# A change to a kernel

A Trainium2 kernel in raw Bass. Each change is traced through the code before it is run; then its result is given, and at the end why.

## The inputs

From the reference program:

~~~python
kernel_name = 'mk_vit_tower_d1_tok_img768_r4_7ef2d5'
~~~

The reference program's inputs, by name, type and shape:

~~~text
x: float32 [64, 224, 224, 3]
L0_tok_W: float32 [768, 192]
L0_tok_b: float32 [192]
L0_attn_W_A: float32 [192, 12]
L0_attn_W_V: float32 [192, 192]
L0_attn_W_proj: float32 [192, 192]
L0_attn_b_proj: float32 [192]
L0_ffn_slot_params: float32 [192, 8, 4]
L0_ffn_scale: float32 []
L0_ffn_W_down: float32 [8, 192, 24]
L0_ffn_b_down: float32 [8, 24]
L0_ffn_W_up: float32 [8, 24, 192]
L0_ffn_b_up: float32 [8, 192]
~~~

## The kernel

This version passes the check below. Parts that the changes do not touch are left out, as marked.

~~~python
import numpy as np
from contextlib import ExitStack
import concourse.bass as bass
from concourse import mybir
from concourse.alu_op_type import AluOpType as ALU
F32 = mybir.dt.float32
ACT = mybir.ActivationFunctionType
AX = mybir.AxisListType
IMAGES, SIDE, PATCH, COLORS = 64, 224, 16, 3
GRID = SIDE // PATCH
TOK = GRID * GRID
HALF = TOK // 2
QTR = HALF // 2
DIM = 192
CH = DIM // 2
PIX = PATCH * COLORS
PDIM = PATCH * PIX
KQ = PDIM // 128
HEADS = 12
HD = DIM // HEADS
GI = 8
GROUPS = IMAGES // GI
GROWS = GI * GRID
QI = 4
NE, NP = 8, 4
SLOTS = NE * NP
HID = DIM // 8
LN_EPS, L2_EPS = 1e-5, 1e-6
VECTOR_LINKS = 33
def tables():
    j = np.arange(HALF)[:, None]
    k_even, k_odd = 2 * np.arange(QTR), 2 * np.arange(QTR) + 1
    def cos_sin(tokens, cos_k, sin_k):
        w = 2 * np.pi / TOK
        return np.cos(w * tokens * cos_k), np.sin(w * tokens * sin_k)
    k = np.concatenate([k_even, k_odd])
    even_c, even_s = cos_sin(j, k_even[None], k_even[None])
    even_s[:, 0] = (-1.0) ** j[:, 0]
    odd_c, odd_s = cos_sin(j, k_odd[None], k_odd[None])
    forward = np.stack([np.concatenate([even_c, even_s], 1), np.concatenate([odd_c, odd_s], 1)], 1)
    t = np.arange(TOK)
    inv_c, inv_s = cos_sin(t[None], k[:, None], k[:, None])
    weight = np.where(k == 0, 1.0, 2.0)[:, None] / TOK
    inv_c, inv_s = inv_c * weight, inv_s * weight
    inv_s[0] = (-1.0) ** t / TOK
    inverse = np.stack([inv_c, inv_s], 1)
    all_c, all_s = cos_sin(t[:, None], k[None], k[None])
    own_s = all_c.copy()
    own_s[:, 0] = (-1.0) ** t
    heads = np.stack([all_c, own_s, -all_s], 1) / TOK
    heads = heads.reshape(2, HALF, 3, HALF).transpose(1, 0, 2, 3)
    mask = np.zeros((128, 2, NE, NP))
    one = np.zeros((128, 1))
    for n in range(NE):
        mask[32 * (n % 4):32 * (n % 4) + HID + 1, n // 4, n, :] = 1.0
        one[32 * (n % 4) + HID] = 1.0
    out = {"ident": np.eye(128), "forward": forward, "inverse": inverse, "heads": heads,
           "mask": mask.reshape(128, 2, SLOTS), "one": one}
    return {n: np.ascontiguousarray(a, dtype=np.float32) for n, a in out.items()}
def build(nc, x, tok_W, tok_b, W_A, W_V, W_proj, b_proj, slot_params, scale, W_down, b_down, W_up,
          b_up, t_ident, t_forward, t_inverse, t_heads, t_mask, t_one, out):
    ctx = ExitStack()
    with ctx:
        def sb(name, shape):
            return ctx.enter_context(nc.sbuf_tensor(name, shape, F32))
        def sem(name):
            return ctx.enter_context(nc.semaphore(name))
# ... lines 68 to 73 left out
        w_tok = sb("w_tok", [128, KQ, DIM])
        b_tok = sb("b_tok", [GROWS, DIM])
        w_a = sb("w_a", [CH, 2, 32])
        w_v = sb("w_v", [CH, 2, DIM])
# ... lines 78 to 87 left out
        b_dn = sb("b_dn", [128, 2])
        x_raw = [sb(f"x_raw{i}", [GROWS, PATCH, GRID // 2 * PIX]) for i in range(2)]
        x_pat = [sb(f"x_pat{i}", [GROWS, PDIM]) for i in range(2)]
        x_t = [sb(f"x_t{i}", [128, KQ, GROWS]) for i in range(2)]
        h_rows = sb("h_rows", [GROWS, GRID, DIM])
        h = sb("h", [HALF, 2, GI, DIM])
        h1 = sb("h1", [HALF, 2, GI, DIM])
# ... lines 95 to 104 left out
        z_t = [sb(f"z_t{i}", [HALF, 2, 128]) for i in range(2)]
        coef = [sb(f"coef{i}", [HALF, 4, QI, HEADS]) for i in range(2)]
        v_own = [sb(f"v_own{i}", [HALF, 2, DIM]) for i in range(2)]
        v_cross = [sb(f"v_cross{i}", [HALF, 2, DIM]) for i in range(2)]
# ... lines 109 to 115 left out
        d_t = [sb(f"d_t{i}", [HALF, 2, 128]) for i in range(2)]
        c_s = [sb(f"c_s{i}", [HALF, 2 * QI, SLOTS]) for i in range(2)]
        c_e = [sb(f"c_e{i}", [HALF, 2 * QI, SLOTS]) for i in range(2)]
        c_n = [sb(f"c_n{i}", [HALF, 2 * QI, SLOTS]) for i in range(2)]
        c_m = sb("c_m", [HALF, 2, 3, 2 * QI])
        c_t = [sb(f"c_t{i}", [128, 2, HALF]) for i in range(2)]
        xs = [sb(f"xs{i}", [128, DIM]) for i in range(2)]
        xs_t = sb("xs_t", [CH, 2, GI, NE, NP])
        hid = sb("hid", [128, 2, GI * NP])
        hid1 = sb("hid1", [128, 2, GI * NP])
        hid_blk = sb("hid_blk", [128, 2, GI, NE, NP])
        y_blk = [sb(f"y_blk{i}", [128, QI, DIM]) for i in range(2)]
        o_sb = [sb(f"o_sb{i}", [HALF, 2, QI, DIM]) for i in range(2)]
        bank = [ctx.enter_context(nc.psum_tensor(f"bank{i}", [128, 512], F32)) for i in range(8)]
        TR, HB, P = bank[0:2], bank[2:4], bank[4:8]
        s_embed = sem("s_embed")
        s_const = sem("s_const")
        s_zero = sem("s_zero")
        s_pool = sem("s_pool")
        s_ready = sem("s_ready")
        s_x = [sem(f"s_x{i}") for i in range(2)]
        s_pat = sem("s_pat")
        s_tr = sem("s_tr")
        s_xt = sem("s_xt")
        s_tok = sem("s_tok")
        s_rows = sem("s_rows")
        s_h = sem("s_h")
        s_var = sem("s_var")
        s_rstd = sem("s_rstd")
        s_xln = sem("s_xln")
        s_sd = sem("s_sd")
        s_A = sem("s_A")
        s_spec = sem("s_spec")
        s_zp = sem("s_zp")
        s_za = sem("s_za")
        s_zv = sem("s_zv")
        s_B = sem("s_B")
        s_v = sem("s_v")
        s_u = sem("s_u")
        s_E = sem("s_E")
        s_mix = sem("s_mix")
        s_D = sem("s_D")
# ... lines 158 to 186 left out
        s_vl = sem("s_vl")
        x_v = x.rearrange("b (i r) (s w) c -> s (b i) r (w c)", r=PATCH, s=2)
        out_v = out.rearrange("(q b) (c p) d -> q p c b d", b=QI, p=HALF)
        first = [
            (ident[:, :], t_ident), (w_tok[:, :, :], tok_W.rearrange("(q p) e -> p q e", p=128)),
            (b_tok[:, :], tok_b.rearrange("(o e) -> o e", o=1).to_broadcast([GROWS, DIM])),
        ]
        consts = [
# ... lines 195 to 202 left out
        padded = [(w_a[:, :, 0:HEADS], W_A.rearrange("(s p) e -> p s e", p=CH))]
        for s in range(2):
            padded.append((w_dn[:, s, :, 0:HID], W_down[:, s * CH:(s + 1) * CH, :].rearrange("n p m -> p n m")))
        for n in range(NE):
            at = 32 * (n % 4)
            padded.append((w_up[at:at + HID, n // 4, :], W_up[n]))
            padded.append((w_up[at + HID:at + HID + 1, n // 4, :], b_up[n:n + 1, :]))
            padded.append((b_dn[at:at + HID, n // 4:n // 4 + 1], b_down[n:n + 1, :].rearrange("o m -> m o")))
        N_CONST = 16 * (len(consts) + len(padded))
        block = ctx.enter_context(nc.Block())
        @block.sync
        def _(sp):
            def held(*values):
                return [v if isinstance(v, int) else sp.snap(v) for v in values]
            def load_x(g):
                first_row, out0, out1 = held(g * GROWS, g * GRID - 7, g * GRID)
                for s in range(2):
                    if not isinstance(g, int) or g > 0:
                        sp.wait_ge(s_pat, (out0, out1)[s])
                    sp.dma_start(x_raw[s][:, :, :], x_v[s, bass.ds(first_row, GROWS)]).then_inc(s_x[s], 16)
            def move_h(g):
                sp.wait_ge(s_rows, g * GRID + GRID)
                for b in range(GI):
                    for c in range(2):
                        r0 = b * GRID + c * (GRID // 2)
                        sp.dma_start(h[:, c, b, :], h_rows[r0:r0 + GRID // 2, :, :]).then_inc(s_h, 16)
            def store(g):
                quad0, quad1, out0, out1 = held(g * 2, g * 2 + 1, g * 8 + 4, g * 8 + 8)
                for q in range(2):
                    sp.wait_ge(s_o, (out0, out1)[q])
                    for c in range(2):
                        sp.dma_start(out_v[bass.ds((quad0, quad1)[q], 1), :, c].rearrange("o p b d -> (o p) b d"),
                                     o_sb[q][:, c, :, :]).then_inc(s_out, 16)
            for dst, src in first[:1]:
                sp.dma_start(dst, src).then_inc(s_embed, 16)
            sp.dma_start(x_raw[0][:, :, :], x_v[0, 0:GROWS]).then_inc(s_x[0], 16)
            for dst, src in first[1:]:
                sp.dma_start(dst, src).then_inc(s_embed, 16)
            sp.dma_start(x_raw[1][:, :, :], x_v[1, 0:GROWS]).then_inc(s_x[1], 16)
            for dst, src in consts:
                sp.dma_start(dst, src).then_inc(s_const, 16)
            sp.wait_ge(s_zero, 1)
            for dst, src in padded:
                sp.dma_start(dst, src).then_inc(s_const, 16)
            sp.sem_inc(s_out, 16)
            load_x(1)
            move_h(0)
            with sp.Fori(0, GROUPS - 2) as g:
                load_x(g + 2)
                move_h(g + 1)
# ... lines 253 to 255 left out
            store(GROUPS - 1)
            sp.wait_ge(s_out, 16 + GROUPS * 64)
        @block.gpsimd
        def _(pool):
# ... lines 260 to 269 left out
            def group(g):
                for q in range(2):
                    b4 = slice(q * QI, q * QI + QI)
                    pool.wait_ge(s_var, g * 2 + q + 1)
                    nc.gpsimd.tensor_tensor(sm[:, 1, :, b4], sm[:, 3, :, b4], neg_halves[0:HALF, :, b4],
                                            ALU.pow).then_inc(s_rstd, 1)
                    for b in range(q * QI, q * QI + QI):
                        pool.wait_ge(s_xln, g * GI + b + 1)
                        if b >= 4:
                            pool.wait_ge(s_A, g * GI + b - 3)
                        a = xln[b % 4]
                        nc.gpsimd.tensor_tensor(sumdif[b % 4][:, 0, :], a[:, 0, :], a[:, 1, :], ALU.add)
                        nc.gpsimd.tensor_tensor(sumdif[b % 4][:, 1, :], a[:, 0, :], a[:, 1, :],
                                                ALU.subtract).then_inc(s_sd, 1)
                def roots(q):
                    b4 = slice(q * QI, q * QI + QI)
                    pool.wait_ge(s_var2, g * 2 + q + 1)
                    nc.gpsimd.tensor_tensor(sm[:, 5, :, b4], sm[:, 2, :, b4], halves[0:HALF, :, b4], ALU.pow)
                    nc.gpsimd.tensor_tensor(sm[:, 6, :, b4], sm[:, 3, :, b4], halves[0:HALF, :, b4],
                                            ALU.pow).then_inc(s_root, 1)
                for b in range(GI):
                    pool.wait_ge(s_v, g * GI + b + 1)
                    if b >= 2:
                        pool.wait_ge(s_E, g * GI + b - 1)
                    u, a, c = u_spec[b % 2], v_own[b % 2], v_cross[b % 2]
                    nc.gpsimd.tensor_tensor(u[:, 0, :], a[:, 0, :], c[:, 1, :], ALU.add)
                    nc.gpsimd.tensor_tensor(u[:, 1, :], a[:, 1, :], c[:, 0, :], ALU.add).then_inc(s_u, 1)
                    if b == 6:
                        roots(0)
                roots(1)
            with pool.Fori(0, GROUPS - 1) as g:
                group(g)
            group(GROUPS - 1)
        @block.scalar
        def _(act):
            def x_evac(g, j):
                n = g * GRID + j
                for i in range(2):
                    if i == 0 and (j >= 2 or not isinstance(g, int) or g > 0):
                        act.wait_ge(s_tok, n - 1)
                    act.wait_ge(s_tr, 2 * n + i + 1)
                    nc.scalar.copy(x_t[j % 2][:, 3 * i:3 * i + 3, :],
                                   TR[i][:, 0:3 * GROWS].rearrange("p (q m) -> p q m", q=3)).then_inc(s_xt, 1)
            def spectra(g, b):
                act.wait_ge(s_A, g * GI + b + 1)
                nc.scalar.copy(spec[b][:, :, :],
                               P[b % 2][0:CH, 0:2 * TOK].rearrange("p (s k) -> p s k", s=2)).then_inc(s_spec, 1)
            def two_halves(bk, parts, n):
                return bk[0:parts, 0:2 * n].rearrange("p (c k) -> p c k", c=2)
            def head_step(g, q, step):
                pa, pb = (P[2], P[3]) if q == 0 else (P[0], P[1])
                act.wait_ge(s_zp, g * 10 + head_order("p", q, step) + 1)
                if step == 0:
                    nc.scalar.copy(zh[q][:, :], pa[:, 0:TOK]).then_inc(s_za, 1)
                elif step == 1:
                    nc.scalar.copy(zh_t[q][:, :, :], two_halves(pb, HALF, 128)).then_inc(s_za, 1)
                elif step == 2:
                    act.wait_ge(s_zv, g * 4 + head_order("v", q, 0) + 1)
                    nc.scalar.activation(z_e[q][:, :], pa[:, 0:TOK], ACT.Exp, bias=z_m[:, q, 0:1],
                                         accum_out=z_m[:, q, 1:2]).then_inc(s_za, 1)
                elif step == 3:
                    nc.scalar.copy(z_t[q][:, :, :], two_halves(pb, HALF, 128)).then_inc(s_za, 1)
                else:
                    c = pa[0:HALF, 0:3 * QI * HEADS].rearrange("p (k b h) -> p k b h", k=3, b=QI)
                    nc.scalar.copy(coef[q][:, 0:3, :, :], c)
                    nc.scalar.mul(coef[q][:, 3, :, :], c[:, 2], -1.0).then_inc(s_za, 1)
            def mixed(g, b):
                act.wait_ge(s_E, g * GI + b + 1)
                if b >= 2:
                    act.wait_ge(s_D, g * GI + b - 1)
                nc.scalar.copy(mix_t[b % 2][0:CH, :, :], two_halves(P[2], CH, TOK)).then_inc(s_mix, 1)
            def xn_evac(g, b):
                act.wait_ge(s_X, g * GI + b + 1)
                nc.scalar.copy(xn_t[b % 2][:, :, :], two_halves(P[b % 2], CH, TOK)).then_inc(s_xnt, 1)
            def logits(g, q):
                act.wait_ge(s_L, g * 2 + q + 1)
                nc.scalar.copy(lg[q][:, :], P[2 + q][:, 0:TOK]).then_inc(s_la, 1)
                act.wait_ge(s_lmax, g * 2 + q + 1)
                nc.scalar.activation(d_e[q][:, :], P[2 + q][:, 0:TOK], ACT.Exp, bias=d_m[:, q, 0:1],
                                     accum_out=d_m[:, q, 1:2]).then_inc(s_la, 1)
            def dispatch_evac(g, q):
                act.wait_ge(s_DT, g * 2 + q + 1)
                nc.scalar.copy(d_t[q][:, :, :], two_halves(P[1 + 2 * q], HALF, 128)).then_inc(s_dt, 1)
            def combine_exp(g, q):
                act.wait_ge(s_csub, g * 2 + q + 1)
                nc.scalar.activation(c_e[q][:, :, :], c_s[q][:, :, :], ACT.Exp).then_inc(s_cexp, 1)
            def combine_evac(g, q):
                act.wait_ge(s_CT, g * 2 + q + 1)
                nc.scalar.copy(c_t[q][:, :, :], two_halves(P[q], 128, HALF)).then_inc(s_ct, 1)
            def slots_evac(g, q):
                act.wait_ge(s_XST, g * 2 + q + 1)
                nc.scalar.copy(xs_t[:, :, q * QI:q * QI + QI].rearrange("p s b n m -> p s (b n m)"),
                               two_halves(P[2 + q], CH, 128)).then_inc(s_xst, 1)
            def gelu(g):
                act.wait_ge(s_DN, g + 1)
                for i in range(2):
                    last = nc.scalar.activation(hid[:, i, :], P[2][:, i * 32:i * 32 + 32], ACT.Gelu,
                                                bias=b_dn[:, i:i + 1])
                last.then_inc(s_gelu, 1)
            def y_evac(g, q):
                act.wait_ge(s_UP, g * 2 + q + 1)
                for b in range(QI):
                    at = slice(32 * b, 32 * b + 32)
                    last = nc.scalar.copy(y_blk[q][at, b, :], P[3 - q][at, 0:DIM])
                last.then_inc(s_yb, 1)
            def group(g, tok):
                def embed(j):
                    if tok:
                        x_evac(g + 1, j)
                for j in range(4):
                    embed(j)
                for b in range(4):
                    spectra(g, b)
                embed(4)
                head_step(g, 0, 0)
                spectra(g, 4)
                spectra(g, 5)
                head_step(g, 0, 1)
                spectra(g, 6)
                spectra(g, 7)
                head_step(g, 0, 2)
                embed(5)
                head_step(g, 1, 0)
                head_step(g, 0, 3)
                embed(6)
                head_step(g, 1, 1)
                head_step(g, 0, 4)
                head_step(g, 1, 2)
                embed(7)
                head_step(g, 1, 3)
                embed(8)
                head_step(g, 1, 4)
                embed(9)
                for b in range(GI):
                    mixed(g, b)
                embed(10)
                for b in range(GI):
                    xn_evac(g, b)
                    if b == 3:
                        logits(g, 0)
                        embed(11)
                logits(g, 1)
                dispatch_evac(g, 0)
                combine_exp(g, 0)
                embed(12)
                dispatch_evac(g, 1)
                combine_exp(g, 1)
                slots_evac(g, 0)
                embed(13)
                combine_evac(g, 0)
                slots_evac(g, 1)
                combine_evac(g, 1)
                gelu(g)
                y_evac(g, 0)
                y_evac(g, 1)
            for j in range(GRID):
                x_evac(0, j)
            act.wait_ge(s_const, N_CONST)
            with act.Fori(0, GROUPS - 1) as g:
                group(g, True)
            group(GROUPS - 1, False)
        @block.vector
        def _(dve):
            links = [0]
            def patches(g, j):
                n = g * GRID + j
                s, w = j // 7, j % 7
                if w == 0:
                    dve.wait_ge(s_x[s], 16 * g + 16)
                if j >= 2 or not isinstance(g, int) or g > 0:
                    dve.wait_ge(s_tr, 2 * n - 2)
                nc.vector.tensor_copy(x_pat[j % 2][:, :].rearrange("p (r c) -> p r c", r=PATCH),
                                      x_raw[s][:, :, w * PIX:(w + 1) * PIX]).then_inc(s_pat, 1)
            def rows(g, j):
                dve.wait_ge(s_tok, g * GRID + j + 1)
                nc.vector.tensor_tensor(h_rows[:, j, :], HB[j % 2][0:GROWS, 0:DIM], b_tok[:, :],
                                        ALU.add).then_inc(s_rows, 1)
            def group(g, tok):
                links[0] = 0
                def link(ins):
                    links[0] += 1
                    ins.then_inc(s_vl, 1)
                    dve.wait_ge(s_vl, g * VECTOR_LINKS + links[0])
                def moments(b4, eps_at):
                    me, mo = st[:, :, b4, 1], st[:, :, b4, 4]
                    nc.vector.tensor_tensor(sm[:, 0, :, b4], me, mo, ALU.add)
                    nc.vector.tensor_tensor(sm[:, 4, :, b4], me, mo, ALU.subtract)
                    link(nc.vector.tensor_tensor(sm[:, 2, :, b4], st[:, :, b4, 2], st[:, :, b4, 5], ALU.add))
                    nc.vector.tensor_scalar(sm[:, 0, :, b4], sm[:, 0, :, b4], 0.5, None, ALU.mult)
                    nc.vector.tensor_scalar(sm[:, 2, :, b4], sm[:, 2, :, b4], 1.0 / DIM, None, ALU.mult)
                    link(nc.vector.scalar_tensor_tensor(sm[:, 4, :, b4], sm[:, 4, :, b4], 0.25,
                                                        sm[:, 4, :, b4], ALU.mult, ALU.mult))
                    link(nc.vector.tensor_tensor(sm[:, 2, :, b4], sm[:, 2, :, b4], sm[:, 4, :, b4], ALU.add))
                    return nc.vector.tensor_scalar(sm[:, 3, :, b4], sm[:, 2, :, b4], LN_EPS, None, ALU.add)
                def norm_stats(q):
                    for b in range(q * QI, q * QI + QI):
                        for c in range(2):
                            last = nc.vector.bn_stats(st[:, c, b, :], h[:, c, b, :])
                    link(last)
                    moments(slice(q * QI, q * QI + QI), 3).then_inc(s_var, 1)
                def norm(b):
                    if b >= 4:
                        dve.wait_ge(s_sd, g * GI + b - 3)
                    for c in range(2):
                        last = nc.vector.tensor_scalar(xln[b % 4][:, c, :], h[:, c, b, :], sm[:, 0, c, b:b + 1],
                                                       sm[:, 1, c, b:b + 1], ALU.subtract, ALU.mult)
                    last.then_inc(s_xln, 1)
                def head_max(q):
                    dve.wait_ge(s_zp, g * 10 + head_order("p", q, 2) + 1)
                    nc.vector.tensor_reduce(z_m[:, q, 0:1], (P[2], P[0])[q][:, 0:TOK], AX.X, ALU.max,
                                            negate=True).then_inc(s_zv, 1)
                def head_norm(q):
                    dve.wait_ge(s_za, g * 10 + head_order("a", q, 2) + 1)
                    link(nc.vector.reciprocal(z_m[:, q, 2:3], z_m[:, q, 1:2]))
                    nc.vector.tensor_scalar(z_n[q][:, :], z_e[q][:, :], z_m[:, q, 2:3], None,
                                            ALU.mult).then_inc(s_zv, 1)
                def products(b):
                    q, i = b // QI, b % QI
                    dve.wait_ge(s_B, g * GI + b + 1)
                    if b >= 2:
                        dve.wait_ge(s_u, g * GI + b - 1)
                    v = P[b % 2][0:HALF, 0:2 * DIM].rearrange("p (s h d) -> p s h d", s=2, d=HD)
                    for dst, c0 in ((v_own, 0), (v_cross, 2)):
                        co = coef_view(coef[q], c0, i)
                        last = nc.vector.tensor_tensor(dst[b % 2][:, :, :].rearrange("p s (h d) -> p s h d", d=HD),
                                                       v, co, ALU.mult)
                    last.then_inc(s_v, 1)
                def residual(b):
                    dve.wait_ge(s_D, g * GI + b + 1)
                    nc.vector.tensor_tensor(h1[:, :, b, :], P[3][0:HALF, 0:2 * DIM].rearrange("p (c d) -> p c d", c=2),
                                            h[:, :, b, :], ALU.add).then_inc(s_h1, 1)
                def stats2(b):
                    dve.wait_ge(s_h1, g * GI + b + 1)
                    for c in range(2):
                        last = nc.vector.bn_stats(st[:, c, b, :], h1[:, c, b, :])
                    return last
                def norm2_var(q):
                    b4 = slice(q * QI, q * QI + QI)
                    link(moments(b4, 3))
                    nc.vector.tensor_scalar(sm[:, 2, :, b4], sm[:, 2, :, b4], float(DIM), None,
                                            ALU.mult).then_inc(s_var2, 1)
                def norm2_scale(q):
                    b4 = slice(q * QI, q * QI + QI)
                    dve.wait_ge(s_root, g * 2 + q + 1)
                    link(nc.vector.scalar_tensor_tensor(sm[:, 7, :, b4], sm[:, 6, :, b4], L2_EPS,
                                                        sm[:, 5, :, b4], ALU.mult, ALU.add))
                    link(nc.vector.reciprocal(sm[:, 1, :, b4], sm[:, 7, :, b4]))
                def unit(b):
                    for c in range(2):
                        last = nc.vector.tensor_scalar(xn[:, b, c, :], h1[:, c, b, :], sm[:, 0, c, b:b + 1],
                                                       sm[:, 1, c, b:b + 1], ALU.subtract, ALU.mult)
                    last.then_inc(s_xn, 1)
                def slot_max(q):
                    dve.wait_ge(s_L, g * 2 + q + 1)
                    dve.wait_ge(s_la, g * 4 + 2 * q + 1)
                    nc.vector.tensor_reduce(d_m[:, q, 0:1], P[2 + q][:, 0:TOK], AX.X, ALU.max,
                                            negate=True).then_inc(s_lmax, 1)
                def slot_recip(q):
                    dve.wait_ge(s_la, g * 4 + 2 * q + 2)
                    link(nc.vector.reciprocal(d_m[:, q, 2:3], d_m[:, q, 1:2]))
                def combine_sub(q):
                    dve.wait_ge(s_LT, g * 2 + q + 1)
                    l_t = P[q][0:HALF, 0:256].rearrange("p (k s) -> p k s", s=SLOTS)
                    link(nc.vector.tensor_reduce(c_m[:, q, 0, :], l_t, AX.X, ALU.max))
                    nc.vector.tensor_tensor(c_s[q][:, :, :], l_t, spread(c_m[:, q, 0, :]),
                                            ALU.subtract).then_inc(s_csub, 1)
                def combine_norm(q):
                    dve.wait_ge(s_cexp, g * 2 + q + 1)
                    link(nc.vector.tensor_reduce(c_m[:, q, 1, :], c_e[q][:, :, :], AX.X, ALU.add))
                    link(nc.vector.reciprocal(c_m[:, q, 2, :], c_m[:, q, 1, :]))
                    nc.vector.tensor_tensor(c_n[q][:, :, :], c_e[q][:, :, :], spread(c_m[:, q, 2, :]),
                                            ALU.mult).then_inc(s_cn, 1)
                def slot_inputs(q):
                    dve.wait_ge(s_XS, g * 2 + q + 1)
                    nc.vector.tensor_scalar(xs[q][:, :], P[2 + q][:, 0:DIM], d_m[:, q, 2:3], None,
                                            ALU.mult).then_inc(s_xs, 1)
                def hidden_blocks():
                    dve.wait_ge(s_gelu, g + 1)
                    link(nc.vector.tensor_scalar(hid1[:, :, :], hid[:, :, :], one[:, 0:1], None, ALU.add))
                    for i in range(2):
                        last = nc.vector.tensor_tensor(hid_blk[:, i], over_experts(hid1[:, i, :]),
                                                       over_images(mask[:, i, :]), ALU.mult)
                    last.then_inc(s_blk, 1)
                def output(u):
                    q, c, pair = u // 4, (u // 2) % 2, u % 2
                    if u % 4 == 0:
                        dve.wait_ge(s_out, 16 + 64 * g)
                    dve.wait_ge(s_Y, g * 8 + u + 1)
                    b0 = q * QI + 2 * pair
                    nc.vector.tensor_tensor(o_sb[q][:, c, 2 * pair:2 * pair + 2, :],
                                            P[u % 2][0:HALF, 0:2 * DIM].rearrange("p (b d) -> p b d", b=2),
                                            h1[:, c, b0:b0 + 2, :], ALU.add).then_inc(s_o, 1)
                def fill(j):
                    if tok:
                        if j < GRID:
                            patches(g + 1, j)
                        if j >= 2:
                            rows(g + 1, j - 2)
                fill(0)
                fill(1)
                dve.wait_ge(s_h, 256 * g + 256)
                norm_stats(0)
                fill(2)
                fill(3)
                dve.wait_ge(s_rstd, g * 2 + 1)
                norm(0)
                norm(1)
                norm(2)
                norm(3)
                norm_stats(1)
                fill(4)
                dve.wait_ge(s_rstd, g * 2 + 2)
                for b in range(4, 8):
                    norm(b)
                fill(5)
                head_max(0)
                fill(6)
                head_norm(0)
                fill(7)
                head_max(1)
                fill(8)
                head_norm(1)
                fill(9)
                products(0)
                products(1)
                fill(10)
                for b in range(2, GI):
                    products(b)
                    residual(b - 2)
                    last = stats2(b - 2)
                    if b == 5:
                        link(last)
                        norm2_var(0)
                norm2_scale(0)
                unit(0)
                unit(1)
                residual(6)
                stats2(6)
                unit(2)
                unit(3)
                fill(11)
                residual(7)
                link(stats2(7))
                norm2_var(1)
                slot_max(0)
                fill(12)
                norm2_scale(1)
                for b in range(4, 8):
                    unit(b)
                slot_recip(0)
                slot_max(1)
                combine_sub(0)
                slot_recip(1)
                fill(13)
                slot_inputs(0)
                combine_sub(1)
                combine_norm(0)
                fill(14)
                slot_inputs(1)
                combine_norm(1)
                hidden_blocks()
                if tok:
                    rows(g + 1, 13)
                for u in range(8):
                    output(u)
                assert links[0] == VECTOR_LINKS, links[0]
            dve.wait_ge(s_embed, 48)
            patches(0, 0)
            patches(0, 1)
            for j in range(GRID):
                if j + 2 < GRID:
                    patches(0, j + 2)
                rows(0, j)
            dve.wait_ge(s_const, N_CONST)
            nc.vector.tensor_tensor(slots_sq[:, :, :], slots[:, :, :], slots[:, :, :], ALU.mult).then_inc(s_ready, 1)
            dve.wait_ge(s_ready, 1)
            nc.vector.tensor_reduce(slot_norm[:, 0], slots_sq[:, :, :].rearrange("p s (n m) -> p s m n", m=NP),
                                    AX.X, ALU.add).then_inc(s_ready, 1)
            dve.wait_ge(s_ready, 3)
            nc.vector.tensor_scalar(slot_norm[:, 2], slot_norm[:, 1], L2_EPS, None, ALU.add).then_inc(s_ready, 1)
            dve.wait_ge(s_ready, 4)
            nc.vector.reciprocal(slot_norm[:, 3], slot_norm[:, 2]).then_inc(s_ready, 1)
            dve.wait_ge(s_ready, 5)
            nc.vector.tensor_scalar(slot_norm[:, 0], slot_norm[:, 3], scale_c[:, 0:1], None,
                                    ALU.mult).then_inc(s_ready, 1)
            dve.wait_ge(s_ready, 6)
            for s in range(2):
                last = nc.vector.tensor_tensor(slots_n[:, s, :].rearrange("p (n m) -> p n m", m=NP),
                                               slots[:, s, :].rearrange("p (n m) -> p n m", m=NP),
                                               slot_norm[:, 0, s, :].unsqueeze(1).to_broadcast([CH, NE, NP]), ALU.mult)
            last.then_inc(s_ready, 1)
            with dve.Fori(0, GROUPS - 1) as g:
                group(g, True)
            group(GROUPS - 1, False)
        @block.tensor
        def _(pe):
            def mm(dst, lhsT, rhs, start=True, stop=True, **kw):
                return nc.tensor.matmul(dst, lhsT, rhs, start=start, stop=stop, **kw)
            def transpose_x(g, j):
                n = g * GRID + j
                pe.wait_ge(s_pat, n + 1)
                for i in range(2):
                    if j >= 1 or not isinstance(g, int) or g > 0:
                        pe.wait_ge(s_xt, 2 * n - 1 + i)
                    for q in range(3):
                        k = 3 * i + q
                        last = nc.tensor.transpose(TR[i][:, q * GROWS:(q + 1) * GROWS],
                                                   x_pat[j % 2][:, k * 128:(k + 1) * 128],
                                                   ident[0:GROWS, 0:GROWS])
                    last.then_inc(s_tr, 1)
            def embed_x(g, j):
                n = g * GRID + j
                if j >= 2 or not isinstance(g, int) or g > 0:
                    pe.wait_ge(s_rows, n - 1)
                for k in range(KQ):
                    if k % 3 == 0:
                        pe.wait_ge(s_xt, 2 * n + 1 + k // 3)
                    last = mm(HB[j % 2][0:GROWS, 0:DIM], x_t[j % 2][:, k, :], w_tok[:, k, :],
                              start=(k == 0), stop=(k == KQ - 1))
                last.then_inc(s_tok, 1)
            def group(g, tok):
                def tr(j):
                    if tok:
                        transpose_x(g + 1, j)
                def em(j):
                    if tok:
                        embed_x(g + 1, j)
                def forward(b):
                    pe.wait_ge(s_sd, g * GI + b + 1)
                    if b >= 2:
                        pe.wait_ge(s_spec, g * GI + b - 1)
                    dst = P[b % 2][0:CH, 0:2 * TOK].rearrange("p (s c k) -> p s c k", s=2, c=2)
                    for s in range(2):
                        for e in range(2):
                            last = mm(dst[:, s, :, e * QTR:(e + 1) * QTR], sumdif[b % 4][:, e, s * CH:(s + 1) * CH],
                                      fwd[:, e, :])
                    last.then_inc(s_A, 1)
                def head_step(q, step):
                    pa, pb = (P[2], P[3]) if q == 0 else (P[0], P[1])
                    if step == 0:
                        pe.wait_ge(s_spec, g * GI + 4 * q + 4)
                        for i in range(QI):
                            for s in range(2):
                                last = mm(pa[32 * i:32 * i + 32, 0:TOK], w_a[:, s, :], spec[4 * q + i][:, s, :],
# ... lines 714 to 723 left out
                    elif step == 3:
                        pe.wait_ge(s_zv, g * 4 + head_order("v", q, 1) + 1)
                        for c in range(2):
                            last = nc.tensor.transpose(pb[0:HALF, c * 128:(c + 1) * 128],
                                                       z_n[q][:, c * HALF:(c + 1) * HALF], ident[:, :])
                    else:
                        pe.wait_ge(s_za, g * 10 + head_order("a", q, 3) + 1)
                        for k in range(3):
# ... lines 732 to 736 left out
                def values(b):
                    if b < 2:
                        pe.wait_ge(s_za, g * 10 + 10)
                    else:
                        pe.wait_ge(s_v, g * GI + b - 1)
                    for c in range(2):
                        for s in range(2):
                            last = mm(P[b % 2][0:HALF, c * DIM:(c + 1) * DIM], spec[b][:, s, c * HALF:(c + 1) * HALF],
                                      w_v[:, s, :], start=(s == 0), stop=(s == 1))
                    last.then_inc(s_B, 1)
                def inverse(b):
                    pe.wait_ge(s_u, g * GI + b + 1)
                    if b >= 1:
                        pe.wait_ge(s_mix, g * GI + b)
                    for s in range(2):
                        for c in range(2):
                            last = mm(P[2][0:CH, s * TOK:(s + 1) * TOK], u_spec[b % 2][:, c, s * CH:(s + 1) * CH],
                                      inv[:, c, :], start=(c == 0), stop=(c == 1))
                    last.then_inc(s_E, 1)
                def project(b):
                    pe.wait_ge(s_mix, g * GI + b + 1)
                    if b >= 1:
                        pe.wait_ge(s_h1, g * GI + b)
                    for c in range(2):
                        tk = slice(c * HALF, (c + 1) * HALF)
                        mm(P[3][0:HALF, c * DIM:(c + 1) * DIM], mix_t[b % 2][0:CH, 0, tk], w_p[0:CH, 0, :], stop=False)
                        last = mm(P[3][0:HALF, c * DIM:(c + 1) * DIM], mix_t[b % 2][:, 1, tk], w_p[:, 1, :],
                                  start=False)
                    last.then_inc(s_D, 1)
                def turn_units(b):
                    pe.wait_ge(s_xn, g * GI + b + 1)
                    if b >= 2:
                        pe.wait_ge(s_xnt, g * GI + b - 1)
                    for s in range(2):
                        for c in range(2):
                            at = s * TOK + c * HALF
                            last = nc.tensor.transpose(P[b % 2][0:CH, at:at + HALF], xn[:, b, c, s * CH:(s + 1) * CH],
                                                       ident[0:HALF, 0:HALF])
                    last.then_inc(s_X, 1)
                def logits(b):
                    q, i = b // QI, b % QI
                    pe.wait_ge(s_xnt, g * GI + b + 1)
                    for s in range(2):
                        last = mm(P[2 + q][32 * i:32 * i + 32, 0:TOK], slots_n[:, s, :], xn_t[b % 2][:, s, :],
                                  start=(s == 0), stop=(s == 1))
                    if i == QI - 1:
                        last.then_inc(s_L, 1)
                def turn_logits(q):
                    pe.wait_ge(s_la, g * 4 + 2 * q + 1)
                    for c in range(2):
                        last = nc.tensor.transpose(P[q][0:HALF, c * 128:(c + 1) * 128],
                                                   lg[q][:, c * HALF:(c + 1) * HALF], ident[:, :])
                    last.then_inc(s_LT, 1)
                def turn_dispatch(q):
                    pe.wait_ge(s_la, g * 4 + 2 * q + 2)
                    for c in range(2):
                        last = nc.tensor.transpose(P[1 + 2 * q][0:HALF, c * 128:(c + 1) * 128],
                                                   d_e[q][:, c * HALF:(c + 1) * HALF], ident[:, :])
                    last.then_inc(s_DT, 1)
                def slot_inputs(q):
                    pe.wait_ge(s_dt, g * 2 + q + 1)
                    for i in range(QI):
                        for c in range(2):
                            last = mm(P[2 + q][32 * i:32 * i + 32, 0:DIM], d_t[q][:, c, 32 * i:32 * i + 32],
                                      xn[:, 4 * q + i, c, :], start=(c == 0), stop=(c == 1))
                    last.then_inc(s_XS, 1)
                def turn_slots(q):
                    pe.wait_ge(s_xs, g * 2 + q + 1)
                    for s in range(2):
                        last = nc.tensor.transpose(P[2 + q][0:CH, s * 128:(s + 1) * 128],
                                                   xs[q][:, s * CH:(s + 1) * CH], ident[:, :])
                    last.then_inc(s_XST, 1)
                def turn_combine(q):
                    pe.wait_ge(s_cn, g * 2 + q + 1)
                    for c in range(2):
                        last = nc.tensor.transpose(P[q][:, c * HALF:(c + 1) * HALF],
                                                   c_n[q][:, c * QI:(c + 1) * QI, :].rearrange("p b s -> p (b s)"),
                                                   ident[0:HALF, 0:HALF])
                    last.then_inc(s_CT, 1)
                def expert_down():
                    pe.wait_ge(s_xst, g * 2 + 2)
                    for n in range(NE):
                        i = n // 4
                        for s in range(2):
                            last = mm(P[2][32 * (n % 4):32 * (n % 4) + 32, 32 * i:32 * i + 32].rearrange(
                                "p (b m) -> p b m", m=NP), w_dn[:, s, n, :], xs_t[:, s, :, n, :],
                                start=(s == 0), stop=(s == 1))
                    last.then_inc(s_DN, 1)
                def expert_up(q):
                    if q == 0:
                        pe.wait_ge(s_blk, g + 1)
                    for i in range(2):
                        last = mm(P[3 - q][:, 0:DIM], hid_blk[:, i, 4 * q:4 * q + 4].rearrange("p b n m -> p (b n m)"),
                                  w_up[:, i, :], start=(i == 0), stop=(i == 1))
                    last.then_inc(s_UP, 1)
                def combine(u):
                    q, c, pair = u // 4, (u // 2) % 2, u % 2
                    if u == 0:
                        pe.wait_ge(s_ct, g * 2 + 2)
                        pe.wait_ge(s_yb, g * 2 + 1)
                    if u == 4:
                        pe.wait_ge(s_yb, g * 2 + 2)
                    if u >= 2:
                        pe.wait_ge(s_o, g * 8 + u - 1)
                    mm(P[u % 2][0:HALF, 0:2 * DIM], c_t[q][:, c, :],
                       y_blk[q][:, 2 * pair:2 * pair + 2, :].rearrange("p b d -> p (b d)")).then_inc(s_Y, 1)
                def fill(j):
                    tr(j)
                    if j >= 1:
                        em(j - 1)
                for j in range(4):
                    fill(j)
                for b in range(4):
                    forward(b)
                fill(4)
                head_step(0, 0)
                forward(4)
# ... lines 854 to 857 left out
                head_step(0, 2)
                fill(5)
                head_step(1, 0)
                head_step(0, 3)
                fill(6)
                head_step(1, 1)
                head_step(0, 4)
                head_step(1, 2)
                fill(7)
                head_step(1, 3)
                fill(8)
                head_step(1, 4)
                values(0)
                values(1)
                fill(9)
                for b in range(GI):
                    inverse(b)
                    if b + 2 < GI:
                        values(b + 2)
                    if b >= 1:
                        project(b - 1)
                    if b == 6:
                        tr(10)
                em(9)
                project(7)
                for q in range(2):
                    turn_units(4 * q)
                    for b in range(4 * q + 1, 4 * q + 4):
                        turn_units(b)
                        logits(b - 1)
                    logits(4 * q + 3)
                    if q == 0:
                        fill(11)
                turn_logits(0)
                turn_dispatch(0)
                fill(12)
                slot_inputs(0)
                turn_logits(1)
                turn_dispatch(1)
                turn_slots(0)
                fill(13)
                slot_inputs(1)
                turn_combine(0)
                turn_slots(1)
                turn_combine(1)
                expert_down()
                em(13)
                expert_up(0)
                expert_up(1)
                for u in range(8):
                    combine(u)
            pe.wait_ge(s_embed, 48)
            transpose_x(0, 0)
            for j in range(GRID):
                if j + 1 < GRID:
                    transpose_x(0, j + 1)
                embed_x(0, j)
# ... lines 915 to 920 left out
HEAD_STEPS = [(0, 0), (0, 1), (0, 2), (1, 0), (0, 3), (1, 1), (0, 4), (1, 2), (1, 3), (1, 4)]
HEAD_VECTOR = [(0, 0), (0, 1), (1, 0), (1, 1)]
def head_order(engine, q, step):
    return (HEAD_VECTOR if engine == "v" else HEAD_STEPS).index((q, step))
def coef_view(c, first, image):
    v = c[:, first:first + 2, image, :]
    return v.unsqueeze(3).to_broadcast([HALF, 2, HEADS, HD])
def spread(v):
    return v.unsqueeze(2).to_broadcast([HALF, 2 * QI, SLOTS])
def over_experts(v):
    return v.rearrange("p (b o m) -> p b o m", o=1, m=NP).to_broadcast([128, GI, NE, NP])
def over_images(v):
    return v.rearrange("p (o n m) -> p o n m", o=1, m=NP).to_broadcast([128, GI, NE, NP])
_INS = ["x", "L0_tok_W", "L0_tok_b", "L0_attn_W_A", "L0_attn_W_V", "L0_attn_W_proj", "L0_attn_b_proj",
        "L0_ffn_slot_params", "L0_ffn_scale", "L0_ffn_W_down", "L0_ffn_b_down", "L0_ffn_W_up", "L0_ffn_b_up"]
def kernel(**inputs):
# ... lines 937 to 940 left out
    for name in _INS:
        a = np.ascontiguousarray(inputs[name])
        if a.ndim == 0 or name == "L0_ffn_scale":
            a = a.reshape(1, 1)
        arrays[f"in_{name}"] = a
    for name, a in tables().items():
        arrays[f"table_{name}"] = a
    for name, a in arrays.items():
        args.append(nc.dram_tensor(name, a.shape, mybir.dt.from_np(a.dtype), kind="ExternalInput").ap())
    args.append(nc.dram_tensor("out", (IMAGES, TOK, DIM), F32, kind="ExternalOutput").ap())
# ... lines 951 to 954 left out
~~~

## The check

Each version is built for the chip and then run in the instruction-level simulator with its race detector on. The run must end, and the outputs must be finite and agree with the reference within bounds. A version can fail by a data race, a semaphore race, a deadlock, NaN or inf, wrong values, a read of memory that it has not written, or a refusal by the build. The simulator fills memory that was never written with NaN and refuses most reads of bytes that still belong to an earlier tile.

## Change 1, to the kernel above

~~~diff
--- before.py
+++ after.py
@@ -25,6 +25,8 @@
 NE, NP = 8, 4
 SLOTS = NE * NP
 HID = DIM // 8
+J_ACT = 4
+J_VEC = GRID - J_ACT
 LN_EPS, L2_EPS = 1e-5, 1e-6
 VECTOR_LINKS = 33
 def tables():
@@ -134,12 +136,13 @@
         s_pool = sem("s_pool")
         s_ready = sem("s_ready")
         s_x = [sem(f"s_x{i}") for i in range(2)]
-        s_pat = sem("s_pat")
+        s_pat_a = sem("s_pat_a")
+        s_pat_v = sem("s_pat_v")
         s_tr = sem("s_tr")
         s_xt = sem("s_xt")
         s_tok = sem("s_tok")
         s_rows = sem("s_rows")
-        s_h = sem("s_h")
+        s_h = [sem(f"s_hq{i}") for i in range(2)]
         s_var = sem("s_var")
         s_rstd = sem("s_rstd")
         s_xln = sem("s_xln")
@@ -215,17 +218,17 @@
             def held(*values):
                 return [v if isinstance(v, int) else sp.snap(v) for v in values]
             def load_x(g):
-                first_row, out0, out1 = held(g * GROWS, g * GRID - 7, g * GRID)
+                first_row, out0, out1 = held(g * GROWS, g * J_VEC - GRID // 2, g * J_VEC)
                 for s in range(2):
                     if not isinstance(g, int) or g > 0:
-                        sp.wait_ge(s_pat, (out0, out1)[s])
+                        sp.wait_ge(s_pat_v, (out0, out1)[s])
                     sp.dma_start(x_raw[s][:, :, :], x_v[s, bass.ds(first_row, GROWS)]).then_inc(s_x[s], 16)
             def move_h(g):
                 sp.wait_ge(s_rows, g * GRID + GRID)
                 for b in range(GI):
                     for c in range(2):
                         r0 = b * GRID + c * (GRID // 2)
-                        sp.dma_start(h[:, c, b, :], h_rows[r0:r0 + GRID // 2, :, :]).then_inc(s_h, 16)
+                        sp.dma_start(h[:, c, b, :], h_rows[r0:r0 + GRID // 2, :, :]).then_inc(s_h[b // QI], 16)
             def store(g):
                 quad0, quad1, out0, out1 = held(g * 2, g * 2 + 1, g * 8 + 4, g * 8 + 8)
                 for q in range(2):
@@ -294,8 +297,7 @@
                     u, a, c = u_spec[b % 2], v_own[b % 2], v_cross[b % 2]
                     nc.gpsimd.tensor_tensor(u[:, 0, :], a[:, 0, :], c[:, 1, :], ALU.add)
                     nc.gpsimd.tensor_tensor(u[:, 1, :], a[:, 1, :], c[:, 0, :], ALU.add).then_inc(s_u, 1)
-                    if b == 6:
-                        roots(0)
+                roots(0)
                 roots(1)
             with pool.Fori(0, GROUPS - 1) as g:
                 group(g)
@@ -310,6 +312,11 @@
                     act.wait_ge(s_tr, 2 * n + i + 1)
                     nc.scalar.copy(x_t[j % 2][:, 3 * i:3 * i + 3, :],
                                    TR[i][:, 0:3 * GROWS].rearrange("p (q m) -> p q m", q=3)).then_inc(s_xt, 1)
+            def patches(g, j):
+                if j == 0:
+                    act.wait_ge(s_x[0], 16 * g + 16)
+                nc.scalar.copy(x_pat[j % 2][:, :].rearrange("p (r c) -> p r c", r=PATCH),
+                               x_raw[0][:, :, j * PIX:(j + 1) * PIX]).then_inc(s_pat_a, 1)
             def spectra(g, b):
                 act.wait_ge(s_A, g * GI + b + 1)
                 nc.scalar.copy(spec[b][:, :, :],
@@ -372,12 +379,19 @@
                     at = slice(32 * b, 32 * b + 32)
                     last = nc.scalar.copy(y_blk[q][at, b, :], P[3 - q][at, 0:DIM])
                 last.then_inc(s_yb, 1)
+            def first_columns(g):
+                patches(g, 0)
+                patches(g, 1)
+                for j in range(J_ACT):
+                    x_evac(g, j)
+                    if j + 2 < J_ACT:
+                        patches(g, j + 2)
             def group(g, tok):
                 def embed(j):
                     if tok:
                         x_evac(g + 1, j)
-                for j in range(4):
-                    embed(j)
+                if tok:
+                    first_columns(g + 1)
                 for b in range(4):
                     spectra(g, b)
                 embed(4)
@@ -422,7 +436,8 @@
                 gelu(g)
                 y_evac(g, 0)
                 y_evac(g, 1)
-            for j in range(GRID):
+            first_columns(0)
+            for j in range(J_ACT, GRID):
                 x_evac(0, j)
             act.wait_ge(s_const, N_CONST)
             with act.Fori(0, GROUPS - 1) as g:
@@ -434,12 +449,11 @@
             def patches(g, j):
                 n = g * GRID + j
                 s, w = j // 7, j % 7
-                if w == 0:
+                if j in (J_ACT, 7):
                     dve.wait_ge(s_x[s], 16 * g + 16)
-                if j >= 2 or not isinstance(g, int) or g > 0:
-                    dve.wait_ge(s_tr, 2 * n - 2)
+                dve.wait_ge(s_tr, 2 * n - 2)
                 nc.vector.tensor_copy(x_pat[j % 2][:, :].rearrange("p (r c) -> p r c", r=PATCH),
-                                      x_raw[s][:, :, w * PIX:(w + 1) * PIX]).then_inc(s_pat, 1)
+                                      x_raw[s][:, :, w * PIX:(w + 1) * PIX]).then_inc(s_pat_v, 1)
             def rows(g, j):
                 dve.wait_ge(s_tok, g * GRID + j + 1)
                 nc.vector.tensor_tensor(h_rows[:, j, :], HB[j % 2][0:GROWS, 0:DIM], b_tok[:, :],
@@ -561,19 +575,18 @@
                                             h1[:, c, b0:b0 + 2, :], ALU.add).then_inc(s_o, 1)
                 def fill(j):
                     if tok:
-                        if j < GRID:
+                        if J_ACT <= j < GRID:
                             patches(g + 1, j)
                         if j >= 2:
                             rows(g + 1, j - 2)
-                fill(0)
-                fill(1)
-                dve.wait_ge(s_h, 256 * g + 256)
+                dve.wait_ge(s_h[0], 128 * g + 128)
                 norm_stats(0)
+                dve.wait_ge(s_h[1], 128 * g + 128)
                 fill(2)
-                fill(3)
                 dve.wait_ge(s_rstd, g * 2 + 1)
                 norm(0)
                 norm(1)
+                fill(3)
                 norm(2)
                 norm(3)
                 norm_stats(1)
@@ -600,17 +613,17 @@
                     if b == 5:
                         link(last)
                         norm2_var(0)
+                residual(6)
+                stats2(6)
                 norm2_scale(0)
                 unit(0)
                 unit(1)
-                residual(6)
-                stats2(6)
+                residual(7)
+                link(stats2(7))
+                norm2_var(1)
                 unit(2)
                 unit(3)
                 fill(11)
-                residual(7)
-                link(stats2(7))
-                norm2_var(1)
                 slot_max(0)
                 fill(12)
                 norm2_scale(1)
@@ -634,10 +647,8 @@
                     output(u)
                 assert links[0] == VECTOR_LINKS, links[0]
             dve.wait_ge(s_embed, 48)
-            patches(0, 0)
-            patches(0, 1)
             for j in range(GRID):
-                if j + 2 < GRID:
+                if J_ACT <= j + 2 < GRID:
                     patches(0, j + 2)
                 rows(0, j)
             dve.wait_ge(s_const, N_CONST)
@@ -667,7 +678,10 @@
                 return nc.tensor.matmul(dst, lhsT, rhs, start=start, stop=stop, **kw)
             def transpose_x(g, j):
                 n = g * GRID + j
-                pe.wait_ge(s_pat, n + 1)
+                if j < J_ACT:
+                    pe.wait_ge(s_pat_a, g * J_ACT + j + 1)
+                else:
+                    pe.wait_ge(s_pat_v, g * J_VEC + j - J_ACT + 1)
                 for i in range(2):
                     if j >= 1 or not isinstance(g, int) or g > 0:
                         pe.wait_ge(s_xt, 2 * n - 1 + i)
@@ -888,9 +902,10 @@
                     logits(4 * q + 3)
                     if q == 0:
                         fill(11)
+                        tr(12)
                 turn_logits(0)
                 turn_dispatch(0)
-                fill(12)
+                em(11)
                 slot_inputs(0)
                 turn_logits(1)
                 turn_dispatch(1)
~~~

### Trace

1. The hunks, in order.
 - Constants `J_ACT = 4`, `J_VEC = 10`.
 - `s_pat` becomes `s_pat_a` and `s_pat_v`; `s_h` becomes a list of two.
 - SP: `load_x` waits on `s_pat_v` with new numbers; `move_h` increments `s_h[b // QI]`.
 - Pool: `roots(0)` moves from inside the loop (b == 6) to after it; it touches `sm`, `s_var2`, `s_root`.
 - ACT: new `patches` (reads `x_raw[0]`, writes `x_pat`) and `first_columns`, used in the prologue and in `group`.
 - DVE: `patches` serves columns 4 to 13 only; fills 0 and 1 go, fill(3) moves; the `s_h` wait splits; residual(6), residual(7) and `norm2_var(1)` move earlier.
 - PE: `transpose_x` picks its semaphore by column; tr(12) moves up after fill(11), and em(11) stays in the place of fill(12).

2. Column counts. ACT increments `s_pat_a` 4 times per group; DVE increments `s_pat_v` 10 times. PE waits `g * J_ACT + j + 1` for j = 0..3 and `g * J_VEC + j - J_ACT + 1` for j = 4..13. Group 0: a 1..4, v 1..10. Group 1: a 5..8, v 11..20. Group 7, j = 13: v 80. Each is the exact increment of its column, and each semaphore has a single incrementing engine.

3. Can `load_x(g)` overwrite `x_raw[0]` while ACT still reads it? The wait is only `s_pat_v >= g * J_VEC - 7`. For g = 1 that is 3: DVE columns 4, 5 and 6 of group 0 are done. Nothing names `s_pat_a` here. DVE column 5 however waits `s_tr >= 2n - 2` = 8, so transposes 0..3 have completed; transpose 3 waited `s_pat_a >= 4`, the increment on ACT's last copy from `x_raw[0]`. Column 6 follows column 5 on the DVE queue, so the third `s_pat_v` increment is behind every ACT read. For g = 2 the wait is 13 and the chain is the same, 14 columns later. `x_raw[1]` is read by DVE columns 7..13 alone and waits 10, 20, and so on, which is the last of them.

4. Is `x_raw[0]` loaded before ACT reads it? `act.wait_ge(s_x[0], 16 * g + 16)` stands at j == 0, the full count of load g. The next load waits for step 3's chain, so two loads never share the count in flight. DVE waits for the same value at j == 4 and for `s_x[1]` at j == 7.

5. ACT writes `x_pat[j % 2]` with no `s_tr` wait of its own; what orders it against PE's reads? `first_columns` runs patch 0, patch 1, evac 0, patch 2, evac 1, patch 3, evac 2, evac 3. Evac 0 waits `s_tr >= 2n + 1` and then `2n + 2`, so both halves of transpose 0 are finished before patch 2 overwrites `x_pat[0]`; evac 1 does this for patch 3. Across groups, evac(13) of the previous group was waited for earlier on ACT, which covers the old columns 12 and 13. DVE column 4 waits for transposes through 2 and column 5 through 3, which also places them behind ACT's patches 2 and 3. The operands are [112, 16, 48] fp32 on both sides, in SBUF, which ScalarE may read and write.

6. Prologue by hand. ACT: patches 0 and 1 after `s_x[0]` reaches 16. PE: tr0, tr1 (needs evac 0), em0, tr2 (patch 2, evac 1), em1, tr3 (patch 3, evac 2), em2, tr4. Evac 2 needs `s_tok >= 1`, and em0 precedes tr2. em2 needs `s_rows >= 1`, from DVE rows(0), which runs with no patch in front of it. DVE at j = 2 makes column 4, waiting `s_tr >= 6`, meaning transposes 0..2; then rows(2) needs em2. tr4 needs that column. No circle forms.

7. Start of a looped group. ACT needs load g+1, which SP issues after `s_pat_v >= (g + 1) * 10`; those columns belong to group g and were made during DVE's previous group (or the prologue). DVE's rows(g+1, 0) in fill(2) needs em0, which needs only ACT's evac 0 and the old rows. em2 needs rows 0; forward(0) needs norms 0 and 1, whose neighbours are fill(3) with rows 1 behind em1. Column 4 in fill(4) needs tr2, ahead of forward on PE, and rows 2 needs em2, likewise ahead. tr4 comes after forward(3), whose norm(2) and norm(3) precede fill(4) on DVE. This closes without a cycle. In the last group `tok` is False and `first_columns`, tr and em all vanish together.

8. `s_h` split. Each half gets 4 images x 2 DMAs x 16 = 128 per group, matching `128 * g + 128`; the wait is for the full sum of the DMAs in flight, so partial engine counts cannot satisfy it. Could rows(g+1, 0) overwrite `h_rows` while the second half is still being read by DMA? `dve.wait_ge(s_h[1], 128 * g + 128)` comes before fill(2), the first writer. norm_stats(0) needs only images 0..3, covered by `s_h[0]`.

9. Pool's roots. roots(0) now follows u(7), which needs products(7) and `s_E >= 8g + 6`. DVE reaches norm2_scale(0), the waiter on `s_root`, after products(7), residual(6) and stats2(6). residual(6) needs project(6), needing mix 6 and inverse(6), which needs u(6), before roots(0) on Pool. project(7) waits `s_h1 >= 8g + 7`, given by residual(6). norm2_var(1) still comes after norm2_scale(0), so `s_var2` stands at 2g+1 until roots(0) has answered. Columns 0:4 and 4:8 of `sm` stay apart.

10. DVE reorder. residual(7) waits for project(7), which on PE is behind tr(10) and em(9): column 10 is in fill(10), evac 9 is on ACT before mixed, rows 7 in fill(9). project(7) precedes turn_units(0), so it does not need unit(2). `link(stats2(7))` covers the `st` values that moments read; stats2(6) is older on the strict FIFO, with norm2_scale(0)'s links waited in between. unit(2) and unit(3) read `sm` slots 0 and 1 in columns 2 and 3, which norm2_var(1) does not write. The link total remains 33 because calls only changed place.

11. tr(12) early. It needs column 12, in DVE fill(12) after slot_max(0), and evac 11, which ACT runs after logits(0). slot_max(0) needs `s_L` from logits(3) and ACT's first copy; both lie before tr(12). fill(12) also holds rows(10), needing em(10), ahead of tr(12) in fill(11). Column 12 waits `s_tr` through transpose 10, already issued. So PE stalls, then resumes; units 4..7 follow fill(12) on DVE. em(11) needs evac 11 and rows(9) from fill(11). rows(11) in fill(13) needs em(11), after turn_dispatch(0), which needs only ACT's exp. tr(13) waits for evac 12, whose combine_exp(0) depends on turn_logits(0), earlier.

12. PSUM for the moved instructions. The Trainium skill's PSUM page warns that two engines on one bank and quadrant at once is an error, so banks need guards. tr(12) writes `TR` after `s_xt` for evac 11 half by half; em writes `HB[j % 2]` after the rows read of two columns earlier. residual(7) reads P[3], while logits into P[3] for q = 1 need units 4..7, later on DVE; logits(0) writes P[2], behind mixed(7) through `s_xnt`.

13. Weighing. Omitted lines (head_step parts, SP lines 253 to 255) cannot be checked for further uses of the renamed semaphores. No printed line shows an unordered access, an unreachable wait or a changed value. The riskiest new access is ACT's read of `x_raw[0]` against SP's reload, and `dve.wait_ge(s_tr, 2 * n - 2)` at column 5 closes it. The forecast is that the version passes.

Verdict before the run: it passes the check (chance of passing: 90 in 100).

### Result

The version passed the check.

## Why change 1 passed

A near version failed with a data race:

~~~text
RaceCondition: Single-core race (core 0)
WRITE(h_rows) without proper synchronization with prior op READ(h_rows) that updates s_hq1 to 16, but this WRITE only waited on s_hq1 >= 0. The prior op is SDMA packets on HWDGE queue of SP (qSPDynamicHW) engines 0,1,2,3,4,5,6 (#52 on engine 0).
Prior Instruction I-109 :  SP DMACopy out=[dt.float32@h_set+768:[[3072, 98], [1, 1], [1, 192]]] in=[dt.float32@h_rows_set+150528:[[2688, 7], [192, 14], [1, 192]]] queue=qSPDynamicHW mode=Copy oob_is_err=True cce_op=AluOpType.bypass single_packet=False ant_dge_precooked=False  update:S[s_hq1]+=16
[cut]
~~~

From that version to this one:

~~~diff
--- before.py
+++ after.py
@@ -582,4 +582,5 @@
                 dve.wait_ge(s_h[0], 128 * g + 128)
                 norm_stats(0)
+                dve.wait_ge(s_h[1], 128 * g + 128)
                 fill(2)
                 dve.wait_ge(s_rstd, g * 2 + 1)
@@ -589,5 +590,4 @@
                 norm(2)
                 norm(3)
-                dve.wait_ge(s_h[1], 128 * g + 128)
                 norm_stats(1)
                 fill(4)
~~~

The easiest break was the split of `s_h`. The old single wait, `dve.wait_ge(s_h, 256 * g + 256)`, covered all 16 row moves before `norm_stats(0)` and before any `rows`. Now `norm_stats(0)` needs only `s_h[0]`, but `fill(2)` calls `rows(g + 1, 0)`, which rewrites column 0 of `h_rows` for all eight images. `dve.wait_ge(s_h[1], 128 * g + 128)` stands before it: 4 images x 2 DMAs x 16 = 128, the full count.

The near version put that wait after `norm(3)`, behind `fill(2)`. Its message says a WRITE of `h_rows` "only waited on s_hq1 >= 0" against DMA I-109. The offsets 150528 / 2688 = 56 rows and 768 / 192 = 4 identify image 4, c = 0, the first move that increments `s_h[1]`. The printed part of the message does not name the writing instruction; likely it is `rows(1, 0)` in `fill(2)`.

The rule comes from the message: an engine's overwrite needs a wait that covers the HWDGE DMA still reading. The Trainium skill's DMA page agrees that only the full increment shows that a DMA has finished.

The other new overlap, SP's reload of `x_raw[0]` against ACT's reads, holds through DVE column 5's wait `s_tr >= 8` and `s_pat_a >= 4` behind it.

On a chip. No chip run of this version is shown, and a pass in the simulator leaves that open.

The trace in hindsight. Step 8 decided it: it asked about `h_rows` and named the line whose move makes the near version fail. Step 13 ranked the `x_raw[0]` reload as riskier; that chain also holds. Step 7 says "forward(0) needs norms 0 and 1"; it waits `s_sd >= 8g + 1`, which Pool gives after norm 0 alone, so the conclusion stands. Step 7 also gives the load that ACT needs the wait `s_pat_v >= (g + 1) * 10`; that is the wait of the load into `x_raw[1]`, while the load into `x_raw[0]` waits only for `(g + 1) * 10 - 7`, as in step 3, so no cycle arises there either. Step 9 reaches project(6) through u(6); on the PE queue it also sits behind inverse(7), hence u(7), still ahead of `roots(0)`. The pass settles, for the simulator, the doubt about left-out lines that step 13 recorded. The recounts of 10 and 4 columns, 33 links and 128 per half agree.

To carry over. When one DMA-completion semaphore is split so that work can start on the first part, check that the wait for the other part still precedes the first overwrite of the DMAs' source buffer, and not merely the first read of their destination.
